# A change to a kernel

A Trainium2 kernel in Tile. Each change is traced through the code before it is run; then its result is given, and at the end why.

## The inputs

The reference program's inputs, by name, type and shape:

~~~text
x: float32 [2, 512, 64, 64]
L0_conv_W_q: float32 [512, 512]
L0_conv_b_q: float32 [512]
L0_conv_W_kv: float32 [512, 1024]
L0_conv_b_kv: float32 [1024]
L0_conv_temperature: float32 [8, 1, 1]
L0_conv_query_embedding: float32 [8, 1, 64]
L0_conv_learnable_tokens: float32 [8, 64, 9]
L0_conv_learnable_bias: float32 [8, 1, 9]
L0_conv_W_sr: float32 [512, 512]
L0_conv_b_sr: float32 [512]
L0_conv_ln_g: float32 [512]
L0_conv_ln_b: float32 [512]
L0_conv_W_proj: float32 [512, 512]
L0_conv_b_proj: float32 [512]
L1_conv_w_q: float32 [512, 512]
L1_conv_w_off1: float32 [64]
L1_conv_b_off1: float32 [64]
L1_conv_w_off2: float32 [2, 64]
L1_conv_w_kv: float32 [1024, 512]
L1_conv_w_out: float32 [512, 512]
L1_conv_b_out: float32 [512]
L2_conv_w1: float32 [32, 512]
L2_conv_b1: float32 [32]
L2_conv_w2: float32 [512, 32]
L2_conv_b2: float32 [512]
L3_conv_Wq: float32 [512, 512]
L3_conv_Wk: float32 [512, 512]
L3_conv_Wv: float32 [512, 512]
L3_conv_Wo: float32 [512, 512]
L3_conv_proj: float32 [256, 64]
~~~

## The kernel

This version passes the check below. Parts that the changes do not touch are left out, as marked.

~~~python
from contextlib import ExitStack
import concourse.bass as bass
import concourse.tile as tile
from concourse import mybir
from concourse._compat import with_exitstack
F32 = mybir.dt.float32
I32 = mybir.dt.int32
AF = mybir.ActivationFunctionType
ALU = mybir.AluOpType
AX = mybir.AxisListType
PSUM = bass.MemoryType.PSUM
P = 128
C = 512
KC = C // P
W = 64
N = W * W
TB = 512
NB = N // TB
NT = TB // P
NH = 8
HD = 64
NK = 256
C_ID, C_GRP, C_MEAN, C_ONE, C_E2, C_TAP, C_Y, C_X, C_MH = (
    0, 128, 256, 384, 512, 514, 540, 572, 573)
C_N = 589
V_BQ, V_BK, V_BSR, V_LNG, V_LNB, V_QE, V_TEMP = 0, 4, 12, 16, 20, 24, 28
V_WOFF, V_BOFF, V_BOUT, V_B2, V_B1, V_LB, V_WOFF2 = 32, 33, 34, 38, 42, 43, 47
V_N = 49
def bcast(ap, axis, n):
    a = ap.unsqueeze(axis)
    shape = list(a.shape)
    shape[axis] = n
    return a.to_broadcast(shape)
class Net:
    def __init__(self, tc, cst, vec):
        self.tc, self.nc = tc, tc.nc
        self.cst, self.vec = cst, vec
        self.ident = cst[:, C_ID:C_ID + P]
        self.grp = cst[:, C_GRP:C_GRP + P]
        self.mean = cst[:, C_MEAN:C_MEAN + P]
        self.one = cst[:, C_ONE:C_ONE + P]
        self.e2 = cst[:, C_E2:C_E2 + 2]
        self.mhalf = cst[:, C_MH:C_MH + 16]
    def group_stats(self, X, sp, pp):
        nc = self.nc
        mv = sp.tile([P, KC, 2], F32, name="gn_mv")
        for kc in range(KC):
            st = sp.tile([P, NB, 6], F32, name="gn_st", bufs=2)
            for b in range(NB):
                nc.vector.bn_stats(st[:, b, :], X[:, kc, b * TB:(b + 1) * TB])
            nc.vector.bn_aggr(mv[:, kc, :], st.rearrange("p b s -> p (b s)"))
        ps = pp.tile([P, TB], F32, name="mm")
        nc.tensor.matmul(ps[:, :KC], self.grp, mv[:, :, 0], start=True, stop=True)
        nmean = sp.tile([P, KC], F32, name="gn_nmean")
        nc.scalar.mul(nmean, ps[:, :KC], -1.0)
        var = sp.tile([P, KC], F32, name="gn_var")
# ... lines 57 to 59 left out
        ps = pp.tile([P, TB], F32, name="mm")
        nc.tensor.matmul(ps[:, :KC], self.grp, var, start=True, stop=True)
        nc.vector.tensor_scalar(var, ps[:, :KC], 1e-5, None, ALU.add)
        rstd = sp.tile([P, KC], F32, name="gn_rstd")
        nc.gpsimd.tensor_tensor(rstd, var, self.mhalf[:, :KC], ALU.pow)
        return nmean, rstd, mv
    def scale_rows(self, w, rstd):
        for kc in range(KC):
            self.nc.vector.tensor_scalar(w[:, kc], w[:, kc], rstd[:, kc:kc + 1], None, ALU.mult)
    def shift_bias(self, dst, w, nmean, pp, add=None):
        nc = self.nc
        oc_n = dst.shape[1]
        ps = pp.tile([P, TB], F32, name="mm")
        for oc in range(oc_n):
            for kc in range(KC):
                nc.tensor.matmul(ps[:, oc:oc + 1], w[:, kc, oc * P:(oc + 1) * P],
                                 nmean[:, kc:kc + 1], start=(kc == 0), stop=(kc == KC - 1))
        if add is None:
            nc.vector.tensor_copy(dst, ps[:, :oc_n])
        else:
            nc.vector.tensor_tensor(dst, ps[:, :oc_n], add, ALU.add)
    def shift_row(self, dst, w, nmean, pp):
        nc = self.nc
        ps = pp.tile([P, TB], F32, name="mm")
        for kc in range(KC):
            nc.tensor.matmul(ps, nmean[:, kc:kc + 1].to_broadcast([P, P]), w[:, kc, :],
                             start=(kc == 0), stop=(kc == KC - 1))
        nc.vector.tensor_copy(dst, ps)
    def project(self, ps, w, X, blk):
        for kc in range(KC):
            self.nc.tensor.matmul(ps, w[:, kc, :], X[:, kc, blk * TB:(blk + 1) * TB],
                                  start=(kc == 0), stop=(kc == KC - 1))
    def head_norm(self, out, raw, sq, sp, pp):
        nc = self.nc
        n = raw.free_size() // P
        ps = pp.tile([P, TB], F32, name="mm")
        for t in range(n):
            nc.tensor.matmul(ps[:, 2 * t:2 * t + 2], sq[:, t * P:(t + 1) * P], self.e2,
                             start=True, stop=True)
        rn = sp.tile([P, 2 * NT], F32, name="hn_rn", bufs=2)
        nc.vector.tensor_scalar(rn[:, :2 * n], ps[:, :2 * n], 1e-24, None, ALU.max)
        nc.gpsimd.tensor_tensor(rn[:, :2 * n], rn[:, :2 * n], self.mhalf[:, :2 * n], ALU.pow)
        re = sp.tile([P, 2 * NT, HD], F32, name="hn_re", bufs=1)
        nc.vector.tensor_copy(re[:, :2 * n], bcast(rn[:, :2 * n], 2, HD))
        ps = pp.tile([P, TB], F32, name="mm")
        for t in range(n):
            nc.tensor.transpose(ps[:, t * P:(t + 1) * P],
                                re[:, 2 * t:2 * t + 2].rearrange("p h c -> p (h c)"), self.ident)
        src = ps[:, :n * P]
        if len(out.shape) == 3:
            src = src.rearrange("p (y x) -> p y x", x=W)
            raw = raw.rearrange("p (y x) -> p y x", x=W)
        nc.vector.tensor_tensor(out, raw, src, ALU.mult)
    def scores(self, pS, q, keys, h):
        lo = h * HD
        for t in range(NT):
            self.nc.tensor.matmul(pS[:, t, :], q[lo:lo + HD, t * P:(t + 1) * P],
                                  keys[lo:lo + HD, :], start=True, stop=True)
    def weighted(self, psO, prob, vals, h, sp, pp):
        nc = self.nc
        pTs = []
        for k2 in range(2):
            pT = sp.tile([P, TB], F32, name="pT", bufs=3)
            pTs.append(pT)
            ps = pp.tile([P, TB], F32, name="mm")
            for t in range(NT):
                nc.tensor.transpose(ps[:, t * P:(t + 1) * P], prob[:, t, k2 * P:(k2 + 1) * P],
                                    self.ident)
            if k2:
                nc.vector.tensor_copy(pT, ps)
            else:
                nc.scalar.copy(pT, ps)
        for k2 in range(2):
            nc.tensor.matmul(psO[h * HD:(h + 1) * HD, :], vals[:, k2, :], pTs[k2],
                             start=(k2 == 0), stop=(k2 == 1))
    def layer0(self, X, Y, sp_scale, tokT, d):
        tc, nc, vec = self.tc, self.nc, self.vec
        with tc.tile_pool(name="l0", bufs=1) as sp:
            xs = sp.tile([P, KC, NK], F32, name="xs")
            with tc.tile_pool(name="l0a", bufs=1) as wp, \
                    tc.tile_pool(name="l0p", bufs=4, space=PSUM) as pp:
                w = wp.tile([P, KC, C], F32, name="w_sr")
                nc.sync.dma_start(w, d["W_sr"].rearrange("(kc p) o -> p kc o", p=P))
                nmean, rstd, _ = self.group_stats(X, sp, pp)
                self.pooled_tokens(X, xs, w, nmean, rstd, wp, pp)
            with tc.tile_pool(name="l0b", bufs=2) as wp, \
                    tc.tile_pool(name="l0s", bufs=2, space=PSUM) as pps, \
                    tc.tile_pool(name="l0m", bufs=3, space=PSUM) as pp, \
                    tc.tile_pool(name="l0o", bufs=1, space=PSUM) as ppo:
                taps = wp.tile([18, 9, P], F32, name="taps", bufs=1)
                nc.sync.dma_start(taps, d["taps"])
                for cc in range(KC):
                    self.local_chunk(X, Y, cc, xs, nmean, rstd, sp_scale, tokT, taps, d,
                                     wp, pps, pp, ppo)
            with tc.tile_pool(name="l0c", bufs=1) as wp, \
                    tc.tile_pool(name="l0q", bufs=4, space=PSUM) as pp:
                w = wp.tile([P, KC, C], F32, name="w_proj")
                nc.sync.dma_start(w, d["W_proj"].rearrange("(kc p) o -> p kc o", p=P))
                pb = wp.tile([1, C], F32, name="pb")
                nc.sync.dma_start(pb, d["bproj_row"])
                for c4 in range(KC):
                    for r in range(8):
                        ps = pp.tile([P, TB], F32, name="mm")
# ... lines 163 to 169 left out
    def pooled_tokens(self, X, xs, w, nmean, rstd, wp, pp):
        nc, vec = self.nc, self.vec
        self.scale_rows(w, rstd)
        bias = wp.tile([P, KC], F32, name="b_sr")
        self.shift_bias(bias, w, nmean, pp, vec[:, V_BSR:V_BSR + KC])
        for blk in range(NB):
            for oc in range(KC):
                ps = pp.tile([P, TB], F32, name="mm")
                self.project(ps, w[:, :, oc * P:(oc + 1) * P], X, blk)
                g = wp.tile([P, TB], F32, name="sr_g", bufs=3)
                nc.scalar.activation(g, ps, AF.Gelu, bias=bias[:, oc:oc + 1])
                h = wp.tile([P, 8, 16], F32, name="sr_h", bufs=3)
                nc.vector.tensor_reduce(h, g.rearrange("p (y b x) -> p y b x", b=16, x=4),
                                        AX.X, ALU.add)
                dst = xs[:, oc, blk * 32:(blk + 1) * 32]
                nc.vector.tensor_reduce(dst.rearrange("p (a b) -> p a b", b=16),
                                        h.rearrange("p (a y) b -> p a b y", y=4), AX.X, ALU.add)
        nc.vector.tensor_scalar(xs, xs, 1.0 / 16, None, ALU.mult)
        ps = pp.tile([P, TB], F32, name="mm")
        for kc in range(KC):
            nc.tensor.matmul(ps[:, :NK], self.mean, xs[:, kc, :], start=(kc == 0),
                             stop=(kc == KC - 1))
        nc.vector.tensor_tensor(xs, xs, bcast(ps[:, :NK], 1, KC), ALU.subtract)
        sq = wp.tile([P, KC, NK], F32, name="ln_sq")
        nc.scalar.activation(sq, xs, AF.Square)
        ps = pp.tile([P, TB], F32, name="mm")
        for t in range(2):
            for kc in range(KC):
                nc.tensor.matmul(ps[:, t:t + 1], sq[:, kc, t * P:(t + 1) * P], self.mean[:, 0:1],
                                 start=(kc == 0), stop=(kc == KC - 1))
        rs = wp.tile([P, 2], F32, name="ln_rs")
        nc.vector.tensor_scalar(rs, ps[:, :2], 1e-5, None, ALU.add)
        nc.gpsimd.tensor_tensor(rs, rs, self.mhalf[:, :2], ALU.pow)
        ps = pp.tile([P, TB], F32, name="mm")
        for t in range(2):
            nc.tensor.matmul(ps[:, t * P:(t + 1) * P], rs[:, t:t + 1].to_broadcast([P, P]),
                             self.ident, start=True, stop=True)
        nc.vector.tensor_tensor(xs, xs, bcast(ps[:, :NK], 1, KC), ALU.mult)
        for kc in range(KC):
            nc.vector.tensor_scalar(xs[:, kc], xs[:, kc], vec[:, V_LNG + kc:V_LNG + kc + 1],
                                    vec[:, V_LNB + kc:V_LNB + kc + 1], ALU.mult, ALU.add)
    def local_chunk(self, X, Y, cc, xs, nmean, rstd, sp_scale, tokT, taps, d, wp, pps, pp, ppo):
        nc, vec = self.nc, self.vec
        c0 = cc * P
        w3 = wp.tile([P, 3, KC, P], F32, name="w3")
        for i, src in enumerate((d["W_q"][:, c0:c0 + P], d["W_kv"][:, c0:c0 + P],
                                 d["W_kv"][:, C + c0:C + c0 + P])):
            nc.sync.dma_start(w3[:, i], src.rearrange("(kc p) o -> p kc o", p=P))
        wq, wk, wv = w3[:, 0], w3[:, 1], w3[:, 2]
        bk = vec[:, V_BK + cc:V_BK + cc + 1]
        ps = pp.tile([P, TB], F32, name="mm")
        for kc in range(KC):
            nc.tensor.matmul(ps[:, :NK], wk[:, kc, :], xs[:, kc, :], start=(kc == 0),
                             stop=(kc == KC - 1))
        kraw = wp.tile([P, TB], F32, name="raw")
        nc.scalar.activation(kraw[:, :NK], ps[:, :NK], AF.Identity, bias=bk)
        ksq = wp.tile([P, TB], F32, name="sq", bufs=1)
        nc.scalar.activation(ksq[:, :NK], ps[:, :NK], AF.Square, bias=bk)
        kp = wp.tile([P, NK], F32, name="kp")
        self.head_norm(kp, kraw[:, :NK], ksq[:, :NK], wp, pp)
        ps = pp.tile([P, TB], F32, name="mm")
        for kc in range(KC):
            nc.tensor.matmul(ps[:, :NK], wv[:, kc, :], xs[:, kc, :], start=(kc == 0),
                             stop=(kc == KC - 1))
        vraw = wp.tile([P, TB], F32, name="raw")
        nc.scalar.activation(vraw[:, :NK], ps[:, :NK], AF.Identity,
                             bias=vec[:, V_BK + KC + cc:V_BK + KC + cc + 1])
        vp = wp.tile([P, 2, P], F32, name="vp")
        ps = pp.tile([P, TB], F32, name="mm")
        for t in range(2):
            nc.tensor.transpose(ps[:, t * P:(t + 1) * P], vraw[:, t * P:(t + 1) * P], self.ident)
        nc.vector.tensor_copy(vp, ps[:, :NK].rearrange("p (t c) -> p t c", t=2))
        for kc in range(KC):
            nc.vector.tensor_scalar(w3[:, :, kc, :], w3[:, :, kc, :], rstd[:, kc:kc + 1], None,
                                    ALU.mult)
        b3 = wp.tile([P, 3], F32, name="b3")
        ps = pp.tile([P, TB], F32, name="mm")
        for i in range(3):
            for kc in range(KC):
                nc.tensor.matmul(ps[:, i:i + 1], w3[:, i, kc, :], nmean[:, kc:kc + 1],
                                 start=(kc == 0), stop=(kc == KC - 1))
        nc.vector.tensor_tensor(b3, ps[:, :3], vec[:, V_BQ:V_BQ + 12].rearrange(
            "p (i c) -> p c i", c=KC)[:, cc, :], ALU.add)
        halo = {}
        def keys(blk):
            kx = wp.tile([P, 10, W + 2], F32, name="kx", bufs=3)
            vx = wp.tile([P, 10, W + 2], F32, name="vx", bufs=3)
            halo[blk] = kx, vx
            ps = pp.tile([P, TB], F32, name="mm")
            self.project(ps, wk, X, blk)
            raw = wp.tile([P, TB], F32, name="raw")
            nc.scalar.activation(raw, ps, AF.Identity, bias=b3[:, 1:2])
            sq = wp.tile([P, TB], F32, name="sq", bufs=1)
            nc.scalar.activation(sq, ps, AF.Square, bias=b3[:, 1:2])
            self.head_norm(kx[:, 1:9, 1:W + 1], raw, sq, wp, pp)
            ps = pp.tile([P, TB], F32, name="mm")
            self.project(ps, wv, X, blk)
            nc.scalar.activation(vx[:, 1:9, 1:W + 1], ps.rearrange("p (y x) -> p y x", x=W),
                                 AF.Identity, bias=b3[:, 2:3])
            for i, t in enumerate((kx, vx)):
                nc.gpsimd.memset(t[:, :, 0:W + 2:W + 1], 0.0)
                if blk == 0:
                    nc.gpsimd.memset(t[:, 0, 1:W + 1], 0.0)
                else:
                    prev = halo[blk - 1][i]
                    nc.gpsimd.tensor_copy(t[:, 0, 1:W + 1], prev[:, 8, 1:W + 1])
                    nc.gpsimd.tensor_copy(prev[:, 9, 1:W + 1], t[:, 1, 1:W + 1])
                if blk == NB - 1:
                    nc.gpsimd.memset(t[:, 9, 1:W + 1], 0.0)
        def attend(blk):
            kx, vx = halo[blk]
            ps = pp.tile([P, TB], F32, name="mm")
            self.project(ps, wq, X, blk)
            raw = wp.tile([P, TB], F32, name="raw")
            nc.scalar.activation(raw, ps, AF.Identity, bias=b3[:, 0:1])
            sq = wp.tile([P, TB], F32, name="sq", bufs=1)
            nc.scalar.activation(sq, ps, AF.Square, bias=b3[:, 0:1])
            qn = wp.tile([P, TB], F32, name="qn", bufs=1)
            self.head_norm(qn, raw, sq, wp, pp)
            qs = wp.tile([P, TB], F32, name="qs")
            nc.vector.tensor_scalar(qs, qn, vec[:, V_QE + cc:V_QE + cc + 1],
                                    sp_scale[:, cc:cc + 1], ALU.add, ALU.mult)
            ps = pp.tile([P, TB], F32, name="mm")
            nc.tensor.matmul(ps[:18, :], tokT[:, cc, :], qn, start=True, stop=True)
            lt = wp.tile([18, TB], F32, name="lt", bufs=1)
            nc.scalar.activation(lt, ps[:18, :], AF.Identity,
                                 bias=vec[:18, V_LB + cc:V_LB + cc + 1])
            ps = pp.tile([P, TB], F32, name="mm")
            for k in range(9):
                dy, dx = divmod(k, 3)
                pr = wp.tile([P, TB], F32, name="prod", bufs=2)
                nc.vector.tensor_tensor(
                    pr.rearrange("p (y x) -> p y x", x=W),
                    qs.rearrange("p (y x) -> p y x", x=W),
                    kx[:, dy:dy + 8, dx:dx + W], ALU.mult)
                nc.tensor.matmul(ps[:18, :], self.cst[:, C_TAP + 8 - k:C_TAP + 26 - k], pr,
                                 start=(k == 0), stop=(k == 8))
            loc = wp.tile([18, TB], F32, name="loc", bufs=1)
            nc.scalar.copy(loc, ps[:18, :])
            ps = pp.tile([P, TB], F32, name="mm")
            for t in range(NT):
                nc.tensor.transpose(ps[:, t * 18:(t + 1) * 18], loc[:, t * P:(t + 1) * P],
                                    self.ident[:18, :18])
            locT = wp.tile([P, NT, 18], F32, name="locT")
            nc.scalar.copy(locT, ps[:, :NT * 18].rearrange("p (t k) -> p t k", k=18))
            psO = ppo.tile([P, TB], F32, name="psO")
            for h in range(2):
                pS = pps.tile([P, NT, NK], F32, name="pS")
                self.scores(pS, qs, kp, h)
                lh = locT[:, :, 9 * h:9 * h + 9]
                nm = wp.tile([P, NT], F32, name="nm")
                nc.vector.tensor_reduce(nm, pS, AX.X, ALU.max, negate=True)
                nl = wp.tile([P, NT], F32, name="nl")
                nc.vector.tensor_reduce(nl, lh, AX.X, ALU.max, negate=True)
                nc.vector.tensor_tensor(nm, nm, nl, ALU.min)
                prob = wp.tile([P, NT, NK], F32, name="prob", bufs=1)
                sm = wp.tile([P, NT], F32, name="sm")
                for t in range(NT):
                    nc.scalar.activation(prob[:, t, :], pS[:, t, :], AF.Exp, bias=nm[:, t:t + 1],
                                         accum_out=sm[:, t:t + 1])
                nc.vector.tensor_tensor(lh, lh, bcast(nm, 2, 9), ALU.add)
# ... lines 331 to 334 left out
                nc.vector.tensor_tensor(lh, lh, bcast(sm, 2, 9), ALU.mult)
                nc.vector.tensor_tensor(prob, prob, bcast(sm, 2, NK), ALU.mult)
                self.weighted(psO, prob, vp[:, :, h * HD:(h + 1) * HD], h, wp, pp)
            ps = pp.tile([P, TB], F32, name="mm")
            for t in range(NT):
                nc.tensor.transpose(ps[:18, t * P:(t + 1) * P], locT[:, t, :], self.ident)
            nc.vector.tensor_tensor(lt, lt, ps[:18, :], ALU.add)
            acc = wp.tile([P, TB], F32, name="acc", bufs=1)
            for k in range(9):
                dy, dx = divmod(k, 3)
                ps = pp.tile([P, TB], F32, name="mm")
                nc.tensor.matmul(ps, taps[:, k, :], lt, start=True, stop=True)
                pr = acc if k == 0 else wp.tile([P, TB], F32, name="prod", bufs=2)
                nc.vector.tensor_tensor(
                    pr.rearrange("p (y x) -> p y x", x=W),
                    vx[:, dy:dy + 8, dx:dx + W],
                    ps.rearrange("p (y x) -> p y x", x=W), ALU.mult)
                if k:
                    nc.gpsimd.tensor_tensor(acc, acc, pr, ALU.add)
            nc.vector.tensor_tensor(Y[:, cc, blk * TB:(blk + 1) * TB], acc, psO, ALU.add)
        keys(0)
        for blk in range(NB):
            if blk + 1 < NB:
                keys(blk + 1)
            attend(blk)
    def layer1(self, X, Y, d):
        tc, nc, vec = self.tc, self.nc, self.vec
        wkv = Y[:, 0, :].rearrange("p (kc o) -> p kc o", kc=KC)
        wo = Y[:, 1, :KC * C].rearrange("p (kc o) -> p kc o", kc=KC)
        nc.sync.dma_start(wkv, d["w_kv1"].rearrange("(kc p) o -> p kc o", p=P))
        nc.sync.dma_start(wo, d["w_out1"].rearrange("(kc p) o -> p kc o", p=P))
        with tc.tile_pool(name="l1", bufs=1) as sp:
            wq = sp.tile([P, KC, C], F32, name="wq1")
            nc.sync.dma_start(wq, d["w_q1"].rearrange("(kc p) o -> p kc o", p=P))
            keys = sp.tile([P, KC, NK], F32, name="keys")
            vals = sp.tile([P, 2, C], F32, name="vals")
            bq = sp.tile([P, KC], F32, name="bq1")
            with tc.tile_pool(name="l1f", bufs=1) as fp:
                feats = fp.tile([P, KC, NK], F32, name="feats")
                with tc.tile_pool(name="l1a", bufs=1) as wp, \
                        tc.tile_pool(name="l1p", bufs=3, space=PSUM) as pp, \
                        tc.tile_pool(name="l1k", bufs=1, space=PSUM) as ppk:
                    grid = wp.tile([P, 2, NK], F32, name="grid")
                    nc.sync.dma_start(grid, d["grid"])
                    nmean, rstd, _ = self.group_stats(X, sp, pp)
                    self.scale_rows(wq, rstd)
                    self.shift_bias(bq, wq, nmean, pp)
                    ycoord, hatx = self.sample_grid(X, wq, bq, grid, wp, pp)
                    self.sample(X, wq, nmean, ycoord, hatx, feats, wp, pp, ppk)
                with tc.tile_pool(name="l1q", bufs=4, space=PSUM) as pp:
                    for oc in range(KC):
                        ps = pp.tile([P, TB], F32, name="mm")
                        for kc in range(KC):
                            nc.tensor.matmul(ps[:, :NK], wkv[:, kc, oc * P:(oc + 1) * P],
                                             feats[:, kc, :], start=(kc == 0),
                                             stop=(kc == KC - 1))
                        nc.vector.tensor_copy(keys[:, oc, :], ps[:, :NK])
                    for t in range(2):
                        ps = pp.tile([P, TB], F32, name="mm")
# ... lines 394 to 398 left out
            with tc.tile_pool(name="l1b", bufs=2) as wp, \
                    tc.tile_pool(name="l1s", bufs=2, space=PSUM) as pps, \
                    tc.tile_pool(name="l1m", bufs=3, space=PSUM) as pp, \
                    tc.tile_pool(name="l1o", bufs=1, space=PSUM) as ppo:
                for blk in range(NB):
                    att = wp.tile([P, KC, TB], F32, name="att")
                    for cc in range(KC):
                        ps = pp.tile([P, TB], F32, name="mm")
                        self.project(ps, wq[:, :, cc * P:(cc + 1) * P], X, blk)
                        q = wp.tile([P, TB], F32, name="q")
                        nc.scalar.activation(q, ps, AF.Identity, bias=bq[:, cc:cc + 1],
                                             scale=HD ** -0.5)
                        psO = ppo.tile([P, TB], F32, name="psO")
                        for h in range(2):
                            pS = pps.tile([P, NT, NK], F32, name="pS")
                            self.scores(pS, q, keys[:, cc, :], h)
                            nm = wp.tile([P, NT], F32, name="nm")
                            nc.vector.tensor_reduce(nm, pS, AX.X, ALU.max, negate=True)
                            prob = wp.tile([P, NT, NK], F32, name="prob")
                            sm = wp.tile([P, NT], F32, name="sm")
                            for t in range(NT):
                                nc.scalar.activation(prob[:, t, :], pS[:, t, :], AF.Exp,
                                                     bias=nm[:, t:t + 1],
                                                     accum_out=sm[:, t:t + 1])
# ... lines 423 to 428 left out
    def add_projected(self, X, w, att, blk, pp, bias=None):
        nc = self.nc
        for oc in range(KC):
            ps = pp.tile([P, TB], F32, name="mm")
            for kc in range(KC):
                nc.tensor.matmul(ps, w[:, kc, oc * P:(oc + 1) * P], att[:, kc, :],
                                 start=(kc == 0), stop=(kc == KC - 1))
            xx = X[:, oc, blk * TB:(blk + 1) * TB]
            if bias is None:
                nc.vector.tensor_tensor(xx, xx, ps, ALU.add)
            else:
                nc.vector.scalar_tensor_tensor(xx, ps, bias[:, oc:oc + 1], xx, ALU.add, ALU.add)
    def sample_grid(self, X, wq, bq, grid, wp, pp):
        nc, vec = self.nc, self.vec
        ycoord = wp.tile([P, NH, NK], F32, name="ycoord")
        hatx = wp.tile([P, NH, NK], F32, name="hatx")
        woff = vec[:, V_WOFF:V_WOFF + 1]
        gb = wp.tile([P, KC], F32, name="gb")
        nc.vector.tensor_scalar(gb, bq, woff, vec[:, V_BOFF:V_BOFF + 1], ALU.mult, ALU.add)
        xneg = wp.tile([P, 1], F32, name="xneg")
        nc.vector.tensor_scalar(xneg, self.cst[:, C_X:C_X + 1], -1.0, None, ALU.mult)
        for cc in range(KC):
            ps = pp.tile([P, TB], F32, name="mm")
# ... lines 452 to 455 left out
            t = wp.tile([P, NK], F32, name="off_t", bufs=2)
            nc.scalar.activation(t, ps[:, :NK], AF.Gelu, bias=gb[:, cc:cc + 1], scale=woff)
            for h in range(2):
                g, lo = 2 * cc + h, h * HD
                ps = pp.tile([P, TB], F32, name="mm")
# ... lines 461 to 465 left out
                xy = wp.tile([P, 2, NK], F32, name="off_xy", bufs=2)
# ... lines 467 to 472 left out
        nc.scalar.activation(hatx, hatx, AF.Abs, bias=xneg)
        nc.scalar.activation(hatx, hatx, AF.Relu, scale=-1.0, bias=1.0)
        return ycoord, hatx
    def sample(self, X, wq, nmean, ycoord, hatx, feats, wp, pp, ppk):
        nc = self.nc
        row = wp.tile([P, C], F32, name="q_row")
        self.shift_row(row, wq, nmean, pp)
        acc = ppk.tile([P, KC, TB], F32, name="acc")
        n_t = N // P
        for t in range(n_t):
            ps = pp.tile([P, TB], F32, name="mm")
# ... lines 484 to 486 left out
            q = wp.tile([P, C], F32, name="q_tok", bufs=2)
            nc.vector.tensor_tensor(q, ps, row, ALU.add)
            wt = wp.tile([P, NH, NK], F32, name="wt", bufs=2)
# ... lines 490 to 499 left out
    def layer2(self, X, Y, d):
        tc, nc, vec = self.tc, self.nc, self.vec
        with tc.tile_pool(name="l2", bufs=1) as sp:
            w1 = sp.tile([P, KC, 32], F32, name="w1")
            nc.sync.dma_start(w1, d["w1"].rearrange("(kc p) e -> p kc e", p=P))
            w2 = sp.tile([32, C], F32, name="w2")
            nc.sync.dma_start(w2, d["w2"])
            with tc.tile_pool(name="l2p", bufs=2, space=PSUM) as pp:
                c0, d0, wts = self.pool_weights(X, w1, w2, sp, pp)
            with tc.tile_pool(name="l2a", bufs=8, space=PSUM) as ppa:
                for cc in range(KC):
                    self.pool_chunk(X, Y, cc, c0, d0, wts, sp, ppa)
    def pool_weights(self, X, w1, w2, sp, pp):
        nc, vec = self.nc, self.vec
        nmean, rstd, mv = self.group_stats(X, sp, pp)
        gap = sp.tile([P, KC], F32, name="gap")
        nc.vector.tensor_tensor(gap, mv[:, :, 0], nmean, ALU.add)
        nc.vector.tensor_tensor(gap, gap, rstd, ALU.mult)
        ps = pp.tile([P, TB], F32, name="mm")
        for kc in range(KC):
            nc.tensor.matmul(ps[:32, :1], w1[:, kc, :], gap[:, kc:kc + 1], start=(kc == 0),
                             stop=(kc == KC - 1))
        mid = sp.tile([32, 1], F32, name="mid")
        nc.scalar.activation(mid, ps[:32, :1], AF.Relu, bias=vec[:32, V_B1:V_B1 + 1])
        ps = pp.tile([P, TB], F32, name="mm")
# ... lines 525 to 527 left out
        s, q, t, fb, fs = (sp.tile([P, KC], F32, name=f"pw_{n}") for n in ("s", "q", "t", "fb", "fs"))
# ... lines 529 to 531 left out
        qi = sp.tile([P, KC], I32, name="pw_qi")
# ... lines 533 to 539 left out
        wts = sp.tile([P, 7, KC], F32, name="pw_w")
# ... lines 541 to 544 left out
        c0 = sp.tile([P, KC], F32, name="pw_c0")
        d0 = sp.tile([P, KC], F32, name="pw_d0")
# ... lines 547 to 553 left out
    def spread_max(self, out, in_, axis):
        nc = self.nc
        if axis == 1:
            a, b, o = in_[:, :W - 2], in_[:, 2:], out[:, 1:W - 1]
            e_in, e_out = in_[:, 1:W - 1:W - 3], out[:, 0:W:W - 1]
        else:
            a, b, o = in_[:, :, :W - 2], in_[:, :, 2:], out[:, :, 1:W - 1]
            e_in, e_out = in_[:, :, 1:W - 1:W - 3], out[:, :, 0:W:W - 1]
        nc.vector.tensor_tensor(o, a, b, ALU.max)
        nc.scalar.copy(e_out, e_in)
    def pool_chunk(self, X, Y, cc, c0, d0, wts, sp, ppa):
# ... lines 565 to 569 left out
        for j in range(1, 7):
# ... lines 571 to 583 left out
            dg = sp.tile([P, P], F32, name="dg", bufs=3)
            nc.vector.tensor_scalar(dg, self.ident, wts[:, j, cc:cc + 1], None, ALU.mult)
            p2 = Y[:, 2 + j % 2, :]
            for b in range(NB):
                if j == 1:
                    acc = ppa.tile([P, TB], F32, name="acc")
# ... lines 590 to 595 left out
    def layer3(self, X, Y, d, dst, after_keys):
        tc, nc, vec = self.tc, self.nc, self.vec
        load = lambda w, name: nc.sync.dma_start(w, d[name].rearrange("(kc p) o -> p kc o", p=P))
        with tc.tile_pool(name="l3", bufs=1) as sp:
            proj = sp.tile([P, NK], F32, name="proj")
            nc.sync.dma_start(proj, d["proj"])
            nc.vector.tensor_scalar(proj, proj, HD ** -0.25, None, ALU.mult)
            e2h = sp.tile([P, 2], F32, name="e2h")
            nc.vector.tensor_scalar(e2h, self.e2, 0.5 * HD ** -0.5, None, ALU.mult)
            ctxm = sp.tile([P, 2, NH, HD], F32, name="ctxm")
            ksum = sp.tile([P, NH, NK], F32, name="ksum")
            with tc.tile_pool(name="l3w", bufs=2) as ww:
                wk = ww.tile([P, KC, C], F32, name="w3")
                load(wk, "Wk3")
                wv = ww.tile([P, KC, C], F32, name="w3")
                load(wv, "Wv3")
                with tc.tile_pool(name="l3a", bufs=1) as wp:
                    diag = wp.tile([P, N // P, NH], F32, name="diag")
                    with tc.tile_pool(name="l3p", bufs=2, space=PSUM) as pps, \
                            tc.tile_pool(name="l3q", bufs=4, space=PSUM) as pp:
                        nmean, rstd, _ = self.group_stats(X, sp, pp)
                        self.feature_keys(X, Y, wk, nmean, rstd, proj, e2h, diag, wp, pps, pp)
                        wq = ww.tile([P, KC, C], F32, name="w3")
                        load(wq, "Wq3")
                        self.context(X, Y, wv, nmean, rstd, proj, diag, ctxm, ksum, wp, pps, pp)
                        wo = ww.tile([P, KC, C], F32, name="w3")
# ... lines 622 to 624 left out
                with tc.tile_pool(name="l3b", bufs=2) as wp, \
                        tc.tile_pool(name="l3s", bufs=2, space=PSUM) as pps, \
                        tc.tile_pool(name="l3m", bufs=3, space=PSUM) as pp, \
                        tc.tile_pool(name="l3o", bufs=1, space=PSUM) as ppo:
                    self.feature_queries(X, wq, wo, nmean, rstd, proj, e2h, ctxm, ksum, dst, wp,
                                         pps, pp, ppo)
    def feature_keys(self, X, Y, wk, nmean, rstd, proj, e2h, diag, wp, pps, pp):
        nc = self.nc
        self.scale_rows(wk, rstd)
        bk = wp.tile([P, KC], F32, name="bk3")
        self.shift_bias(bk, wk, nmean, pp)
        top = wp.tile([P, NH, NB], F32, name="top")
        for blk in range(NB):
            for cc in range(KC):
                ps = pp.tile([P, TB], F32, name="mm")
# ... lines 640 to 644 left out
                for h in range(2):
                    pS = pps.tile([P, NT, NK], F32, name="pS")
                    self.scores(pS, k, proj, h)
                    nc.vector.tensor_reduce(top[:, 2 * cc + h, blk:blk + 1], pS, AX.XY, ALU.max)
        t8 = wp.tile([P, NH], F32, name="top8")
        nc.vector.tensor_reduce(t8, top, AX.X, ALU.max)
        ps = pp.tile([P, TB], F32, name="mm")
        nc.tensor.transpose(ps[:NH, :P], t8, self.ident)
        m8 = wp.tile([NH, 1], F32, name="m8")
        nc.vector.tensor_reduce(m8, ps[:NH, :P], AX.X, ALU.max)
        ps = pp.tile([P, TB], F32, name="mm")
# ... lines 656 to 659 left out
    def half_norms(self, dst, k, e2h, wp, pp):
        nc = self.nc
        sq = wp.tile([P, TB], F32, name="sq", bufs=2)
        nc.gpsimd.tensor_tensor(sq, k, k, ALU.mult)
        ps = pp.tile([P, TB], F32, name="mm")
        for t in range(NT):
            nc.tensor.matmul(ps[:, 2 * t:2 * t + 2], sq[:, t * P:(t + 1) * P], e2h, start=True,
                             stop=True)
        nc.vector.tensor_copy(dst, ps[:, :2 * NT].rearrange("p (t h) -> p t h", h=2))
    def context(self, X, Y, wv, nmean, rstd, proj, diag, ctxm, ksum, wp, pps, pp):
        nc = self.nc
        self.scale_rows(wv, rstd)
        row = wp.tile([P, C], F32, name="v_row")
        self.shift_row(row, wv, nmean, pp)
        acc = wp.tile([HD + 1, NH, NK], F32, name="ctx")
        for blk in range(NB):
            va = wp.tile([P, NT, NH, HD + 1], F32, name="va", bufs=2)
            nc.gpsimd.memset(va[:, :, :, HD:], 1.0)
            for t in range(NT):
                lo = blk * TB + t * P
                ps = pp.tile([P, TB], F32, name="mm")
# ... lines 681 to 685 left out
            for g in range(NH):
                pS = pps.tile([P, NT, NK], F32, name="pS")
                self.scores(pS, Y[:, g // 2, blk * TB:(blk + 1) * TB], proj, g % 2)
                kf = wp.tile([P, NT, NK], F32, name="kf", bufs=2)
# ... lines 690 to 693 left out
                ps = pp.tile([P, TB], F32, name="mm")
# ... lines 695 to 701 left out
        for g in range(NH):
            ps = pp.tile([P, TB], F32, name="mm")
# ... lines 704 to 707 left out
        for i in range(0, NH, 2):
            ps = pp.tile([P, TB], F32, name="mm")
# ... lines 710 to 713 left out
    def feature_queries(self, X, wq, wo, nmean, rstd, proj, e2h, ctxm, ksum, dst, wp, pps, pp, ppo):
        nc = self.nc
        self.scale_rows(wq, rstd)
        bq = wp.tile([P, KC], F32, name="bq3", bufs=1)
        self.shift_bias(bq, wq, nmean, pp)
        for blk in range(NB):
            att = wp.tile([P, KC, TB], F32, name="att", bufs=1)
            for cc in range(KC):
                ps = pp.tile([P, TB], F32, name="mm")
                self.project(ps, wq[:, :, cc * P:(cc + 1) * P], X, blk)
                q = wp.tile([P, TB], F32, name="q")
                nc.scalar.activation(q, ps, AF.Identity, bias=bq[:, cc:cc + 1])
                dq = wp.tile([P, NT, 2], F32, name="dq")
                self.half_norms(dq, q, e2h, wp, pp)
                psO = ppo.tile([P, TB], F32, name="psO")
                for h in range(2):
                    g = 2 * cc + h
                    pS = pps.tile([P, NT, NK], F32, name="pS")
                    self.scores(pS, q, proj, h)
                    nm = wp.tile([P, NT], F32, name="nm")
                    nc.vector.tensor_reduce(nm, pS, AX.X, ALU.max, negate=True)
                    nc.vector.tensor_tensor(nm, nm, dq[:, :, h], ALU.subtract)
                    qf = wp.tile([P, NT, NK], F32, name="qf")
                    sm = wp.tile([P, NT], F32, name="sm")
                    for t in range(NT):
                        nc.scalar.activation(qf[:, t, :], pS[:, t, :], AF.Exp, bias=nm[:, t:t + 1])
                        junk = wp.tile([P, NK], F32, name="junk")
# ... lines 741 to 752 left out
    def softplus(self, sp):
        nc = self.nc
        t = self.vec[:, V_TEMP:V_TEMP + KC]
        out = sp.tile([P, KC], F32, name="softplus")
        with self.tc.tile_pool(name="spl", bufs=1) as tp:
            u, w, e, m = (tp.tile([P, KC], F32, name=f"spl_{i}") for i in "uwem")
# ... lines 759 to 772 left out
def tile_net(ctx: ExitStack, tc: tile.TileContext, d, out, layers=4, batches=2):
    nc = tc.nc
    cp = ctx.enter_context(tc.tile_pool(name="const", bufs=1))
    cst = cp.tile([P, C_N], F32, name="cst")
    nc.sync.dma_start(cst, d["cst"])
    vec = cp.tile([P, V_N], F32, name="vec")
    nc.sync.dma_start(vec, d["vec"])
    tokT = cp.tile([P, KC, 18], F32, name="tokT")
    nc.sync.dma_start(tokT, d["tok"])
    big = [cp.tile([P, KC, N], F32, name=f"big{i}") for i in range(2)]
    net = Net(tc, cst, vec)
    sp_scale = net.softplus(cp)
    def load(X, b):
        src = d["x"][b].rearrange("(kc p) h w -> p kc (h w)", p=P)
        for kc in range(KC):
            nc.sync.dma_start(X[:, kc, :], src[:, kc, :])
    load(big[0], 0)
    for b in range(batches):
        X, Y = big[b % 2], big[(b + 1) % 2]
# ... lines 792 to 804 left out
def arrays_of(i):
# ... lines 806 to 821 left out
    def cols(v):
        return v.reshape(-1, P).T
    vec = np.zeros((P, V_N), f)
# ... lines 825 to 832 left out
    vec[:, V_WOFF] = np.tile(a["L1_conv_w_off1"], 2)
    vec[:, V_BOFF] = np.tile(a["L1_conv_b_off1"], 2)
# ... lines 835 to 838 left out
    vec[:, V_WOFF2:V_WOFF2 + 2] = np.tile(a["L1_conv_w_off2"].T, (2, 1))
    taps = (np.arange(18)[:, None, None]
            == 9 * (p[None, None, :] // HD) + np.arange(9)[None, :, None]).astype(f)
# ... lines 842 to 845 left out
    arrays = {
# ... lines 847 to 854 left out
        "Wo3": a["L3_conv_Wo"], "proj": np.tile(a["L3_conv_proj"].T, (2, 1)),
    }
    return {f"in_{k}": np.ascontiguousarray(v) for k, v in arrays.items()}
def build(arrays, layers=4, batches=2):
    import concourse.bacc as bacc
    nc = bacc.Bacc("TRN2", target_bir_lowering=False, num_devices=1)
    d = {k[3:]: nc.dram_tensor(k, v.shape, mybir.dt.from_np(v.dtype), kind="ExternalInput").ap()
         for k, v in arrays.items()}
    out = nc.dram_tensor("out", (2, C, W, W), F32, kind="ExternalOutput").ap()
    with tile.TileContext(nc) as tc:
        tile_net(tc, d, out, layers=layers, batches=batches)
    return nc
def kernel(**inputs):
    from concourse.bass_utils import run_bass_kernel_spmd
    arrays = arrays_of(inputs)
    r = run_bass_kernel_spmd(build(arrays), [arrays], core_ids=[0])
    return r.results[0]["out"]
~~~

## The check

Each version is built for the chip and then run in the instruction-level simulator with its race detector on. The run must end, and the outputs must be finite and agree with the reference within bounds. A version can fail by a data race, a semaphore race, a deadlock, NaN or inf, wrong values, a read of memory that it has not written, or a refusal by the build. The simulator fills memory that was never written with NaN and refuses most reads of bytes that still belong to an earlier tile. Tile gives a tile its slot at its first write; tiles of one tag take their slots in the order in which the code first writes them, while other ready work may be reordered; a deadlock over slots is found when the kernel is built.

## Change 1, to the kernel above

~~~diff
--- before.py
+++ after.py
@@ -31,6 +31,10 @@
     shape = list(a.shape)
     shape[axis] = n
     return a.to_broadcast(shape)
+def in_turn(*gens):
+    gens = list(gens)
+    while gens:
+        gens = [g for g in gens if next(g, gens) is not gens]
 class Net:
     def __init__(self, tc, cst, vec):
         self.tc, self.nc = tc, tc.nc
@@ -119,7 +123,7 @@
         nc = self.nc
         pTs = []
         for k2 in range(2):
-            pT = sp.tile([P, TB], F32, name="pT", bufs=3)
+            pT = sp.tile([P, TB], F32, name="pT", bufs=2)
             pTs.append(pT)
             ps = pp.tile([P, TB], F32, name="mm")
             for t in range(NT):
@@ -148,9 +152,14 @@
                     tc.tile_pool(name="l0o", bufs=1, space=PSUM) as ppo:
                 taps = wp.tile([18, 9, P], F32, name="taps", bufs=1)
                 nc.sync.dma_start(taps, d["taps"])
+                steps = []
                 for cc in range(KC):
-                    self.local_chunk(X, Y, cc, xs, nmean, rstd, sp_scale, tokT, taps, d,
-                                     wp, pps, pp, ppo)
+                    steps += self.local_chunk(X, Y, cc, xs, nmean, rstd, sp_scale, tokT, taps, d,
+                                              wp, pps, pp, ppo)
+                in_turn(steps[0][0]())
+                for i, (_, attend) in enumerate(steps):
+                    ahead = [steps[i + 1][0]()] if i + 1 < len(steps) else []
+                    in_turn(attend(), *ahead)
             with tc.tile_pool(name="l0c", bufs=1) as wp, \
                     tc.tile_pool(name="l0q", bufs=4, space=PSUM) as pp:
                 w = wp.tile([P, KC, C], F32, name="w_proj")
@@ -211,61 +220,74 @@
     def local_chunk(self, X, Y, cc, xs, nmean, rstd, sp_scale, tokT, taps, d, wp, pps, pp, ppo):
         nc, vec = self.nc, self.vec
         c0 = cc * P
-        w3 = wp.tile([P, 3, KC, P], F32, name="w3")
-        for i, src in enumerate((d["W_q"][:, c0:c0 + P], d["W_kv"][:, c0:c0 + P],
-                                 d["W_kv"][:, C + c0:C + c0 + P])):
-            nc.sync.dma_start(w3[:, i], src.rearrange("(kc p) o -> p kc o", p=P))
-        wq, wk, wv = w3[:, 0], w3[:, 1], w3[:, 2]
-        bk = vec[:, V_BK + cc:V_BK + cc + 1]
-        ps = pp.tile([P, TB], F32, name="mm")
-        for kc in range(KC):
-            nc.tensor.matmul(ps[:, :NK], wk[:, kc, :], xs[:, kc, :], start=(kc == 0),
-                             stop=(kc == KC - 1))
-        kraw = wp.tile([P, TB], F32, name="raw")
-        nc.scalar.activation(kraw[:, :NK], ps[:, :NK], AF.Identity, bias=bk)
-        ksq = wp.tile([P, TB], F32, name="sq", bufs=1)
-        nc.scalar.activation(ksq[:, :NK], ps[:, :NK], AF.Square, bias=bk)
-        kp = wp.tile([P, NK], F32, name="kp")
-        self.head_norm(kp, kraw[:, :NK], ksq[:, :NK], wp, pp)
-        ps = pp.tile([P, TB], F32, name="mm")
-        for kc in range(KC):
-            nc.tensor.matmul(ps[:, :NK], wv[:, kc, :], xs[:, kc, :], start=(kc == 0),
-                             stop=(kc == KC - 1))
-        vraw = wp.tile([P, TB], F32, name="raw")
-        nc.scalar.activation(vraw[:, :NK], ps[:, :NK], AF.Identity,
-                             bias=vec[:, V_BK + KC + cc:V_BK + KC + cc + 1])
-        vp = wp.tile([P, 2, P], F32, name="vp")
-        ps = pp.tile([P, TB], F32, name="mm")
-        for t in range(2):
-            nc.tensor.transpose(ps[:, t * P:(t + 1) * P], vraw[:, t * P:(t + 1) * P], self.ident)
-        nc.vector.tensor_copy(vp, ps[:, :NK].rearrange("p (t c) -> p t c", t=2))
-        for kc in range(KC):
-            nc.vector.tensor_scalar(w3[:, :, kc, :], w3[:, :, kc, :], rstd[:, kc:kc + 1], None,
-                                    ALU.mult)
-        b3 = wp.tile([P, 3], F32, name="b3")
-        ps = pp.tile([P, TB], F32, name="mm")
-        for i in range(3):
+        own, halo, made = {}, {}, {}
+        def setup():
+            w3 = wp.tile([P, 3, KC, P], F32, name="w3")
+            for i, src in enumerate((d["W_q"][:, c0:c0 + P], d["W_kv"][:, c0:c0 + P],
+                                     d["W_kv"][:, C + c0:C + c0 + P])):
+                nc.sync.dma_start(w3[:, i], src.rearrange("(kc p) o -> p kc o", p=P))
+            wk, wv = w3[:, 1], w3[:, 2]
+            bk = vec[:, V_BK + cc:V_BK + cc + 1]
+            ps = pp.tile([P, TB], F32, name="mm")
             for kc in range(KC):
-                nc.tensor.matmul(ps[:, i:i + 1], w3[:, i, kc, :], nmean[:, kc:kc + 1],
-                                 start=(kc == 0), stop=(kc == KC - 1))
-        nc.vector.tensor_tensor(b3, ps[:, :3], vec[:, V_BQ:V_BQ + 12].rearrange(
-            "p (i c) -> p c i", c=KC)[:, cc, :], ALU.add)
-        halo = {}
+                nc.tensor.matmul(ps[:, :NK], wk[:, kc, :], xs[:, kc, :], start=(kc == 0),
+                                 stop=(kc == KC - 1))
+            kraw = wp.tile([P, TB], F32, name="raw")
+            nc.scalar.activation(kraw[:, :NK], ps[:, :NK], AF.Identity, bias=bk)
+            ksq = wp.tile([P, TB], F32, name="sq", bufs=1)
+            nc.scalar.activation(ksq[:, :NK], ps[:, :NK], AF.Square, bias=bk)
+            yield
+            kp = wp.tile([P, NK], F32, name="kp")
+            self.head_norm(kp, kraw[:, :NK], ksq[:, :NK], wp, pp)
+            yield
+            ps = pp.tile([P, TB], F32, name="mm")
+            for kc in range(KC):
+                nc.tensor.matmul(ps[:, :NK], wv[:, kc, :], xs[:, kc, :], start=(kc == 0),
+                                 stop=(kc == KC - 1))
+            vraw = wp.tile([P, TB], F32, name="raw")
+            nc.scalar.activation(vraw[:, :NK], ps[:, :NK], AF.Identity,
+                                 bias=vec[:, V_BK + KC + cc:V_BK + KC + cc + 1])
+            yield
+            vp = wp.tile([P, 2, P], F32, name="vp")
+            ps = pp.tile([P, TB], F32, name="mm")
+            for t in range(2):
+                nc.tensor.transpose(ps[:, t * P:(t + 1) * P], vraw[:, t * P:(t + 1) * P],
+                                    self.ident)
+            nc.vector.tensor_copy(vp, ps[:, :NK].rearrange("p (t c) -> p t c", t=2))
+            for kc in range(KC):
+                nc.vector.tensor_scalar(w3[:, :, kc, :], w3[:, :, kc, :], rstd[:, kc:kc + 1],
+                                        None, ALU.mult)
+            yield
+            b3 = wp.tile([P, 3], F32, name="b3")
+            ps = pp.tile([P, TB], F32, name="mm")
+            for i in range(3):
+                for kc in range(KC):
+                    nc.tensor.matmul(ps[:, i:i + 1], w3[:, i, kc, :], nmean[:, kc:kc + 1],
+                                     start=(kc == 0), stop=(kc == KC - 1))
+            nc.vector.tensor_tensor(b3, ps[:, :3], vec[:, V_BQ:V_BQ + 12].rearrange(
+                "p (i c) -> p c i", c=KC)[:, cc, :], ALU.add)
+            own.update(w3=w3, b3=b3, kp=kp, vp=vp)
+            yield
+        def projected(i, blk):
+            ps = pp.tile([P, TB], F32, name="mm")
+            self.project(ps, own["w3"][:, i], X, blk)
+            raw = wp.tile([P, TB], F32, name="raw")
+            nc.scalar.activation(raw, ps, AF.Identity, bias=own["b3"][:, i:i + 1])
+            sq = wp.tile([P, TB], F32, name="sq", bufs=1)
+            nc.scalar.activation(sq, ps, AF.Square, bias=own["b3"][:, i:i + 1])
+            return raw, sq
         def keys(blk):
             kx = wp.tile([P, 10, W + 2], F32, name="kx", bufs=3)
             vx = wp.tile([P, 10, W + 2], F32, name="vx", bufs=3)
             halo[blk] = kx, vx
-            ps = pp.tile([P, TB], F32, name="mm")
-            self.project(ps, wk, X, blk)
-            raw = wp.tile([P, TB], F32, name="raw")
-            nc.scalar.activation(raw, ps, AF.Identity, bias=b3[:, 1:2])
-            sq = wp.tile([P, TB], F32, name="sq", bufs=1)
-            nc.scalar.activation(sq, ps, AF.Square, bias=b3[:, 1:2])
+            raw, sq = projected(1, blk)
+            yield
+            ps = pp.tile([P, TB], F32, name="mm")
+            self.project(ps, own["w3"][:, 2], X, blk)
+            nc.scalar.activation(vx[:, 1:9, 1:W + 1], ps.rearrange("p (y x) -> p y x", x=W),
+                                 AF.Identity, bias=own["b3"][:, 2:3])
+            yield
             self.head_norm(kx[:, 1:9, 1:W + 1], raw, sq, wp, pp)
-            ps = pp.tile([P, TB], F32, name="mm")
-            self.project(ps, wv, X, blk)
-            nc.scalar.activation(vx[:, 1:9, 1:W + 1], ps.rearrange("p (y x) -> p y x", x=W),
-                                 AF.Identity, bias=b3[:, 2:3])
             for i, t in enumerate((kx, vx)):
                 nc.gpsimd.memset(t[:, :, 0:W + 2:W + 1], 0.0)
                 if blk == 0:
@@ -276,35 +298,40 @@
                     nc.gpsimd.tensor_copy(prev[:, 9, 1:W + 1], t[:, 1, 1:W + 1])
                 if blk == NB - 1:
                     nc.gpsimd.memset(t[:, 9, 1:W + 1], 0.0)
-        def attend(blk):
-            kx, vx = halo[blk]
-            ps = pp.tile([P, TB], F32, name="mm")
-            self.project(ps, wq, X, blk)
-            raw = wp.tile([P, TB], F32, name="raw")
-            nc.scalar.activation(raw, ps, AF.Identity, bias=b3[:, 0:1])
-            sq = wp.tile([P, TB], F32, name="sq", bufs=1)
-            nc.scalar.activation(sq, ps, AF.Square, bias=b3[:, 0:1])
+            yield
+        def prepare(blk):
+            if blk == 0:
+                yield from setup()
+                yield from keys(0)
+            raw, sq = projected(0, blk)
+            yield
+            if blk + 1 < NB:
+                yield from keys(blk + 1)
+            kx = halo[blk][0]
             qn = wp.tile([P, TB], F32, name="qn", bufs=1)
             self.head_norm(qn, raw, sq, wp, pp)
             qs = wp.tile([P, TB], F32, name="qs")
             nc.vector.tensor_scalar(qs, qn, vec[:, V_QE + cc:V_QE + cc + 1],
                                     sp_scale[:, cc:cc + 1], ALU.add, ALU.mult)
+            yield
             ps = pp.tile([P, TB], F32, name="mm")
             nc.tensor.matmul(ps[:18, :], tokT[:, cc, :], qn, start=True, stop=True)
-            lt = wp.tile([18, TB], F32, name="lt", bufs=1)
+            lt = wp.tile([18, TB], F32, name="lt")
             nc.scalar.activation(lt, ps[:18, :], AF.Identity,
                                  bias=vec[:18, V_LB + cc:V_LB + cc + 1])
             ps = pp.tile([P, TB], F32, name="mm")
             for k in range(9):
                 dy, dx = divmod(k, 3)
-                pr = wp.tile([P, TB], F32, name="prod", bufs=2)
+                pr = wp.tile([P, TB], F32, name="prod", bufs=3)
                 nc.vector.tensor_tensor(
                     pr.rearrange("p (y x) -> p y x", x=W),
                     qs.rearrange("p (y x) -> p y x", x=W),
                     kx[:, dy:dy + 8, dx:dx + W], ALU.mult)
                 nc.tensor.matmul(ps[:18, :], self.cst[:, C_TAP + 8 - k:C_TAP + 26 - k], pr,
                                  start=(k == 0), stop=(k == 8))
-            loc = wp.tile([18, TB], F32, name="loc", bufs=1)
+                if k % 3 == 2:
+                    yield
+            loc = wp.tile([18, TB], F32, name="loc", tag="prod", bufs=3)
             nc.scalar.copy(loc, ps[:18, :])
             ps = pp.tile([P, TB], F32, name="mm")
             for t in range(NT):
@@ -312,16 +339,22 @@
                                     self.ident[:18, :18])
             locT = wp.tile([P, NT, 18], F32, name="locT")
             nc.scalar.copy(locT, ps[:, :NT * 18].rearrange("p (t k) -> p t k", k=18))
+            made[blk] = qs, lt, locT
+            yield
+        def attend(blk):
+            qs, lt, locT = made.pop(blk)
+            vx = halo[blk][1]
             psO = ppo.tile([P, TB], F32, name="psO")
             for h in range(2):
                 pS = pps.tile([P, NT, NK], F32, name="pS")
-                self.scores(pS, qs, kp, h)
+                self.scores(pS, qs, own["kp"], h)
                 lh = locT[:, :, 9 * h:9 * h + 9]
                 nm = wp.tile([P, NT], F32, name="nm")
                 nc.vector.tensor_reduce(nm, pS, AX.X, ALU.max, negate=True)
                 nl = wp.tile([P, NT], F32, name="nl")
                 nc.vector.tensor_reduce(nl, lh, AX.X, ALU.max, negate=True)
                 nc.vector.tensor_tensor(nm, nm, nl, ALU.min)
+                yield
                 prob = wp.tile([P, NT, NK], F32, name="prob", bufs=1)
                 sm = wp.tile([P, NT], F32, name="sm")
                 for t in range(NT):
@@ -334,29 +367,30 @@
                 nc.vector.reciprocal(sm, sm)
                 nc.vector.tensor_tensor(lh, lh, bcast(sm, 2, 9), ALU.mult)
                 nc.vector.tensor_tensor(prob, prob, bcast(sm, 2, NK), ALU.mult)
-                self.weighted(psO, prob, vp[:, :, h * HD:(h + 1) * HD], h, wp, pp)
+                yield
+                self.weighted(psO, prob, own["vp"][:, :, h * HD:(h + 1) * HD], h, wp, pp)
+                yield
             ps = pp.tile([P, TB], F32, name="mm")
             for t in range(NT):
                 nc.tensor.transpose(ps[:18, t * P:(t + 1) * P], locT[:, t, :], self.ident)
             nc.vector.tensor_tensor(lt, lt, ps[:18, :], ALU.add)
+            yield
             acc = wp.tile([P, TB], F32, name="acc", bufs=1)
             for k in range(9):
                 dy, dx = divmod(k, 3)
                 ps = pp.tile([P, TB], F32, name="mm")
                 nc.tensor.matmul(ps, taps[:, k, :], lt, start=True, stop=True)
-                pr = acc if k == 0 else wp.tile([P, TB], F32, name="prod", bufs=2)
+                pr = acc if k == 0 else wp.tile([P, TB], F32, name="prod", bufs=3)
                 nc.vector.tensor_tensor(
                     pr.rearrange("p (y x) -> p y x", x=W),
                     vx[:, dy:dy + 8, dx:dx + W],
                     ps.rearrange("p (y x) -> p y x", x=W), ALU.mult)
                 if k:
                     nc.gpsimd.tensor_tensor(acc, acc, pr, ALU.add)
+                if k % 3 == 2:
+                    yield
             nc.vector.tensor_tensor(Y[:, cc, blk * TB:(blk + 1) * TB], acc, psO, ALU.add)
-        keys(0)
-        for blk in range(NB):
-            if blk + 1 < NB:
-                keys(blk + 1)
-            attend(blk)
+        return [(lambda b=b: prepare(b), lambda b=b: attend(b)) for b in range(NB)]
     def layer1(self, X, Y, d):
         tc, nc, vec = self.tc, self.nc, self.vec
         wkv = Y[:, 0, :].rearrange("p (kc o) -> p kc o", kc=KC)
~~~

### Trace

1. The diff, hunk by hunk.
 - `in_turn` is new: a round-robin over generators.
 - `weighted`: tag `pT` goes from 3 slots to 2.
 - `layer0`: `local_chunk` now returns steps. The first `prepare` runs alone, then each `attend` alternates with the next `prepare`.
 - `local_chunk`: the setup becomes generator `setup()`, publishing `w3`, `b3`, `kp`, `vp` through `own`. `projected(i, blk)` is new and allocates `mm`, `raw`, `sq`.
 - `keys`: the v projection moves ahead of `head_norm`, with yields.
 - `prepare`: projects q, runs `keys(blk + 1)`, then normalises q. `lt` goes from 1 slot to 2, `prod` from 2 to 3, and `loc` joins tag `prod`.
 - `attend`: takes `qs, lt, locT` from `made`, with yields added.

2. `in_turn`. Does `next(g, gens) is not gens` work while `gens` is being rebound? The name is rebound only after the comprehension finishes, so the default and the comparand are the same old list. A bare `yield` gives None, which keeps the generator; exhaustion returns the list, which drops it. The loop ends once all are exhausted.

3. The step list. `[(lambda b=b: prepare(b), lambda b=b: attend(b)) for b in range(NB)]` binds `b` early, and `prepare`, `attend`, `own`, `halo`, `made` are closures of one `local_chunk` call, hence one `cc`. `steps` has 4 x 8 = 32 entries. `in_turn(steps[0][0]())` drains prepare 0. Trip i=0 runs attend 0 with prepare 1; i=7 runs attend 7 of cc=0 with prepare 0 of cc=1; i=31 has `ahead = []`. `made[blk]` is set before the matching `attend` starts, because each `in_turn` drains all its generators.

4. Names read before they are written. `own.update(...)` comes at the end of `setup()`, and `prepare(0)` runs `setup()` first, then `keys(0)`, then `projected(0, 0)`. `halo[blk]` is filled by `keys(blk)`, which runs in prepare blk-1, or in prepare 0 for blocks 0 and 1. `halo[blk - 1]` therefore exists. The last row of `kx[blk]` is written by `keys(blk + 1)` before the tap products read it, and for blk = 7 by the memset. No name is missing.

5. Space in `l0b`. `pT` loses one 2048-byte slot and `loc` loses its own 2048-byte slot by joining `prod`; `lt` gains 2048 and `prod` gains 2048. The printed changes net to 0 bytes per partition. PSUM pools are unchanged: `pS` is 4 x 256 x 4 = 4096 bytes, two banks, twice; `mm` three banks; `psO` one; 8 in total.

6. Tag `raw`, 2 slots (`wp` has `bufs=2`). In `prepare(0)` the order is kraw, vraw, raw of keys(0), raw of q block 0, raw of keys(1). The keys(0) raw is consumed by its `head_norm` before q is projected. When raw of keys(1) arrives, q's raw is still live in one slot and the other is free. Two live tiles in two slots fit.

7. Tag `sq`, 1 slot. `sq = wp.tile([P, TB], F32, name="sq", bufs=1)` stands inside `projected`, which both q and k call. First trip, by hand, with blk = 0:
 - `setup`: `ksq` takes the slot; `head_norm(kp, ...)` reads it and it is released.
 - `keys(0)`: sq(k0) takes the slot; `self.head_norm(kx[:, 1:9, 1:W + 1], raw, sq, wp, pp)` reads it and it is released.
 - `raw, sq = projected(0, blk)`: sq(q0) takes the slot by the Square activation.
 - `yield from keys(blk + 1)`: calls `projected(1, 1)`, whose Square activation is the first write of sq(k1).
 - Only after that generator ends does the code reach `self.head_norm(qn, raw, sq, wp, pp)`, the one reader of sq(q0).
 So sq(k1) needs a slot that sq(q0) still owns, and sq(q0)'s last reader stands later in the code. In the old code `keys(blk + 1)` finished with its `sq` before `attend(blk)` made q's.

8. Can reordering rescue this? Ready work may be moved, so could q's `head_norm` be scheduled ahead of sq(k1)'s write? Its reader is the matmul on `sq[:, t * P:(t + 1) * P]`, which writes a fresh `mm` tile. In code order the `mm` tiles after q's projection are:
 - A: projection of k1.
 - B: projection of v1.
 - C: first tile of `head_norm` for k1, whose first write reads sq(k1).
 - D: the transpose tile of that same `head_norm`.
 - E: first tile of `head_norm` for q0, whose first write reads sq(q0).
 Tiles of one tag are first written in the code's order, so E comes after C and D. C's first write needs sq(k1). sq(k1) needs the release of sq(q0). That release needs E's matmul. E waits for C. The cycle is closed.

9. Does a free `mm` slot break it? `mm` has 3 slots, but the constraint is the order of first writes within the tag, not the count: even with a free slot, E cannot precede C. A itself cannot be released either, since its second reader is the blocked Square. No read of sq(q0) comes earlier: between `projected(0, blk)` and the q `head_norm`, the generator only yields and runs `keys`. In this first `in_turn` no other generator is running, so no interleaving alters the order.

10. Middle and last trips. For blk = 3 the same order recurs: sq(q3), then sq(k4), then the read of sq(q3). For blk = 7, `if blk + 1 < NB` is false, so that trip alone has no conflict. The first trip already sticks.

11. Other tags, briefly. `qn` (1 slot) is read by `qs` and the `tokT` matmul inside the same `prepare`, before the next `qn`. `lt`, `locT` and `qs` have 2 slots, one for the block in `attend` and one for the block in `prepare`. `kx`/`vx` with 3 slots hold blocks blk, blk+1 and blk+2 while `attend(blk)` still reads `vx` of blk, which fits three. `pT` with 2 slots covers the two per `weighted` call. At a chunk change, `w3`, `kp`, `vp` and `b3` have 2 slots.

12. Operand legality. `projected` uses the same matmul and ACT forms with `own["w3"][:, i]` in place of `wq`/`wk`. `loc` as `[18, TB]` in a `[P, TB]` slot keeps its free size of 2048 bytes. GpSimd operations still touch SBUF only, as the Trainium skill's PSUM page requires.

13. Weighing. Names, space and the new round-robin hold up. The single `sq` slot, held by q across `keys(blk + 1)`, combines with the ordered `mm` tag into a circular wait on every schedule, already in the first `prepare(0)` of cc = 0. Nothing runs in the simulator before it, since slot deadlocks are found while the kernel is built. The forecast is a deadlock.

Verdict before the run: it deadlocks (chance of passing: 3 in 100).

### Result

The version deadlocked.

~~~text
DeadlockException: Deadlock detected!
Tile w3_4348 (needed by I-4349, InstDMACopy from kernel.py::228) is waiting for a slot of tag 'w3' (without tag= or offset=, a tile's tag is its name) of pool 'l0b' (bufs=2); all of that tag's slots are held by w3_2387, w3_545.
Tile sq_657 (needed by I-658, InstActivation from kernel.py::277) is waiting for a slot of tag 'sq' (without tag= or offset=, a tile's tag is its name) of pool 'l0b' (bufs=1); all of that tag's slots are held by sq_646.
If the tiles on a line above must be live at the same time, raise bufs= for their tag or give some of them another tag.
  line 904, in kernel: r = run_bass_kernel_spmd(build(arrays), [arrays], core_ids=[0])
  line 898, in build: with tile.TileContext(nc) as tc:
~~~

## Trying a fix

Step 7, with step 8's order of `mm` tiles, found it: sq_657 is the k1 square, sq_646 the q0 square holding the one slot. w3_4348, blocked by w3_2387 and w3_545, is the third chunk queued behind. Repair: project q after `keys(blk + 1)`; no slot added.

~~~diff
--- before.py
+++ after.py
@@ -304,8 +304,8 @@
                 yield from setup()
                 yield from keys(0)
-            raw, sq = projected(0, blk)
-            yield
             if blk + 1 < NB:
                 yield from keys(blk + 1)
+            raw, sq = projected(0, blk)
+            yield
             kx = halo[blk][0]
             qn = wp.tile([P, TB], F32, name="qn", bufs=1)
~~~

Each `sq` now meets its `head_norm` before the next `sq` is written, and `attend` takes none. Across yields only the tap sum holds an `mm` tile, leaving two of three. `vx` peaks at three live tiles, also at a chunk change; `qs`, `lt` and `locT` at two. No bytes are added, whereas a second `sq` slot would cost 2048 per partition. The remaining risk is a fault in the interleaving that the deadlock hid; passing is likely. Chance of passing: 91 in 100.

The patched version passed the check.

The patched version passed, so the reordered `prepare` builds and its outputs and the interleaving with `attend` hold in the simulator; it was not run on a chip. The patch cures the fault for the check and leaves the round-robin whole. It gives up q's projection ahead of `keys(blk + 1)`. By the code, running the q `head_norm` before `keys` would also break the cycle and keep that projection early; no run tested it. The printed code shows no other place to mend.

## Why change 1 failed

A one-slot tag needs the last reader of each tile to be able to run before the next tile's first write. Tile orders first writes within a tag as the code writes them, so a reader that itself opens a tile of another tag cannot move ahead of that tag's earlier tiles. Before the change, `keys(blk + 1)` had finished with its `sq` when `attend(blk)` made q's.

On a chip. The build stops while the instructions are being ordered, so no program exists and nothing reaches a chip.

On a chip. The build stops while the instructions are being ordered, so no program exists and nothing reaches a chip.

The trace in hindsight. Steps 7 and 8 decided it, and both hold. The recount gives 32 steps, a net of 0 bytes from the four tag edits, and 4 + 3 + 1 = 8 PSUM banks, all as the trace has them. Step 11 did not foresee the `w3` line, which likely only follows from the stall. The trace named no second fault, and the run of the patched version showed none. Its pass agrees with steps 2 to 5, 11 and 12 as far as the simulator goes. It does not run the `raw` order of step 6, since q's `raw` is now made after that of `keys(blk + 1)` has been read, but the message lists no wait on that tag. No finding rested on left-out lines.

To carry over. When straight-line code is split into generators or a shared helper, list for each tag the first write and last read of its tiles in the new order, nested `yield from` calls included. Where more tiles of the tag are first written in between than it has free slots, check that the last reader of an earlier tile can still run first. It cannot if it opens a tile of another tag whose earlier tiles need the tile that waits for the slot.
